# A change to a kernel

A Trainium2 kernel in Tile for eight cores. Each change is traced through the code before it is run; then its result is given, and at the end why.

## The inputs

From the reference program:

~~~python
kernel_name = 'mk_flamingo_gated_d1_seqx_r4_92b591'
~~~

The reference program's inputs, by name, type and shape, before any split over the cores:

~~~text
x: bfloat16 [8, 100, 1024]
ctx_4096: bfloat16 [8, 361, 1024]
g_xattn: bfloat16 [1]
g_ffn: bfloat16 [1]
L0_ffn_W_gate: bfloat16 [1024, 8]
L0_ffn_b_gate: bfloat16 [8]
L0_ffn_W_e: bfloat16 [8, 1024, 1024]
L0_ffn_b_e: bfloat16 [8, 1024]
~~~

## The kernel

This version passes the check below.

~~~python
from concourse import bass, mybir
from concourse.libnrt import get_dma_mask_from_physical, logical_to_physical_core_id, PhysicalAddress
from concourse.kernels.custom_comms.operand import DstId, remote_transfer
BF = mybir.dt.bfloat16
F32 = mybir.dt.float32
ALU = mybir.AluOpType
ACT = mybir.ActivationFunctionType
AX = mybir.AxisListType
ALL = ("core_a", "core_b", "hbm")
NT = 100
NK = 361
D = 1024
NE = 8
C = 64
KC = D // 128
KT = ((0, 128), (128, 128), (256, 105))
EPS = 1e-5
HH = D // 2
QS = ((0, 256), (256, 256))
EORD = (0, 2, 4, 6, 1, 3, 5, 7)
EARLY = 8
OVE = [mybir.EngineType.PE, mybir.EngineType.Activation, mybir.EngineType.DVE]
def input_shard_spec():
    return {
        "x": (ALL, None, None),
        "ctx_4096": (ALL, None, None),
        "L0_ffn_W_e": (None, None, "hbm"),
        "L0_ffn_b_e": (None, "hbm"),
    }
def _bits(mask, n, skip=0):
    e = [i for i in range(16) if mask >> i & 1][skip:skip + n]
    assert len(e) == n
    return sum(1 << i for i in e)
class Peers:
    def __init__(self, arm):
        self.rank = arm.logical % NE
        base = arm.logical - self.rank
        self.me = arm.pa
        self.pa = []
        for r in range(NE):
            ph = logical_to_physical_core_id(base + r, arm.pa.node_id, trn_type="TRN2")
            self.pa.append(PhysicalAddress.from_phys(ph))
        assert self.pa[self.rank].phys == arm.pa.phys, (self.pa[self.rank].phys, arm.pa.phys)
    def mask(self, r):
        return get_dma_mask_from_physical(self.me.phys, self.pa[r].phys)
    def id(self, r):
        return DstId(rid=self.pa[r].rid, pnc=self.pa[r].pnc)
def kernel(tc, ins, outs):
    nc = tc.nc
    x, ctx = ins["x"], ins["ctx_4096"]
    Wg, bg = ins["L0_ffn_W_gate"], ins["L0_ffn_b_gate"]
    We, be = ins["L0_ffn_W_e"], ins["L0_ffn_b_e"]
    gx, gf = ins["g_xattn"], ins["g_ffn"]
    out = outs[0]
    with (
        tc.sbuf_pool(name="sb", bufs=1) as sb,
        tc.psum_pool(name="ps", bufs=1) as ps,
    ):
        def T(shape, dt, name):
            return sb.tile(shape, dt, name=name)
        def pm(name="m"):
            return ps.tile([128, 512], F32, tag="m", bufs=4, name=name)
        def pa(shape, name, dt=BF):
            return ps.tile(shape, dt, tag="ta", bufs=2, name=name)
        def pd(shape, name, dt=BF):
            return ps.tile(shape, dt, tag="td", bufs=2, name=name)
        xn_m = T([NT, D], BF, "xn_m")
        pk_m = T([NT, 2, NE], BF, "pk_m")
        x1h = T([NT, 2, HH], F32, "x1h")
        og = [[T([NT, 4, 2, w], BF, f"og{q}{b}") for b in range(2)] for q, (o, w) in enumerate(QS)]
        with tc.collective(
            replica_groups=[list(range(NE))],
            shared_outs=[xn_m[:], pk_m[:], x1h[:]] + [g[:] for gs in og for g in gs], sems=8,
        ) as cc:
            s_xn, s_pk, s_x1 = cc.sems[0:3]
            s_g0 = cc.sems[3]
            s_g = [cc.sems[4:6], cc.sems[6:8]]
            with tc.manual_schedule(engines={mybir.EngineType.PE, mybir.EngineType.Activation, mybir.EngineType.DVE, mybir.EngineType.SP}):
                x_sb = T([NT, D], BF, "x_sb")
                ctx_sb = T([128, 3, D + 18], BF, "ctx_sb")
                w_sb = T([128, NE, KC, HH], BF, "w_sb")
                wg_sb = T([128, KC, 9], BF, "wg_sb")
                b_sb = T([128, NE, HH], BF, "b_sb")
                be_sb = T([128, HH], BF, "be_sb")
                sm = T([128, 16], BF, "sm")
                gate = T([1, 16], BF, "gate")
                ones = T([128, 512], BF, "ones")
                pk = T([NT, 2, NE], BF, "pk")
                wt = T([128, 1], F32, "wt")
                nc.vector.memset(wt[:], 0.0)
                nc.vector.memset(ones[:], 1.0)
                nc.vector.memset(wg_sb[:, :, 8:9], 1.0)
                nc.scalar.activation(wt[:], wt[:], ACT.Exp)
                nc.sync.dma_start(out=ctx_sb[:, 0, 0:D], in_=ctx[0, 0:128, :])
                nc.scalar.dma_start(out=x_sb[:], in_=x[0])
                for t, (o, n) in enumerate(KT):
                    if t:
                        nc.sync.dma_start(out=ctx_sb[:n, t, 0:D], in_=ctx[0, o:o + n, :])
                nc.sync.dma_start(out=wg_sb[:, :, 0:8], in_=Wg[:, :].rearrange("(p k) e -> p k e", k=KC))
                nc.sync.dma_start(out=sm[:, 0:1], in_=gx[:].unsqueeze(0).broadcast_to([128, 1]))
                nc.sync.dma_start(out=sm[:, 1:2], in_=gf[:].unsqueeze(0).broadcast_to([128, 1]))
                nc.sync.dma_start(out=sm[:, 8:16], in_=bg[:].unsqueeze(0).broadcast_to([128, NE]))
                def load_w(q, e):
                    o, w = QS[q]
                    nc.sync.dma_start(
                        out=w_sb[:, e, :, o:o + w], in_=We[e, :, o:o + w].rearrange("(p k) h -> p k h", k=KC)
                    )
                for e in EORD[:EARLY]:
                    load_w(0, e)
                def warm(n):
                    m = pd([128, 512], "warm", F32)
                    for _ in range(n):
                        nc.tensor.matmul(m[:], ones[:, 0:128], ones[:], start=True, stop=True)
                ident = T([128, 128], BF, "ident")
                upper = T([128, 128], BF, "upper")
                iot = T([NT, NE, C], BF, "iot")
                nc.gpsimd.affine_select(ident[:], ones[:, 0:128], pattern=[[1, 128]], compare_op=ALU.is_equal, fill=0.0, base=0, channel_multiplier=-1)
                nc.gpsimd.affine_select(upper[:], ones[:, 0:128], pattern=[[1, 128]], compare_op=ALU.is_gt, fill=0.0, base=0, channel_multiplier=-1)
                mhalf = T([128, 1], F32, "mhalf")
                nc.gpsimd.memset(mhalf[:], -0.5)
                nc.gpsimd.iota(iot[:], pattern=[[0, NE], [1, C]], base=-128, channel_multiplier=0, allow_small_or_imprecise_dtypes=True)
                tieb = T([NT, NE], F32, "tieb")
                nc.gpsimd.iota(tieb[:], pattern=[[1, NE]], base=0, channel_multiplier=0, allow_small_or_imprecise_dtypes=True)
                nc.gpsimd.memset(be_sb[:], 0.0)
                ctxT = T([128, KC, 384], BF, "ctxT")
                nc.gpsimd.tensor_copy(ctxT[:, :, NK:NK + NE], wg_sb[:, :, 0:8])
                def rstd(var, name):
                    r = T([NT, 1], F32, name)
                    nc.gpsimd.tensor_tensor(r[:], var, mhalf[:NT], op=ALU.pow)
                    return r
                xT = T([128, KC, NT], BF, "xT")
                NS = NK + NE
                A, S = pm("A"), pm("S")
                KA = 3
                def flip(dst, src, n, w):
                    v = src.rearrange("q (p k) -> q k p", k=KC)
                    ta = pa([128, KA, 128], "fa")
                    td = pd([128, KC - KA, 128], "fd")
                    for k in range(KC):
                        o = ta[:, k, 0:n] if k < KA else td[:, k - KA, 0:n]
                        nc.tensor.transpose(o, v[:, k], ident[:n, :n])
                    nc.scalar.copy(dst[:, 0:KA], ta[:, :, 0:n])
                    nc.vector.tensor_copy(dst[:, KA:KC], td[:, :, 0:n])
                def ctx_T(t):
                    o, n = KT[t]
                    flip(ctxT[:, :, o:o + n], ctx_sb[:n, t, 0:D], n, D)
                warm(4)
                ctx_T(0)
                flip(xT[:], x_sb[:], NT, D)
                ctx_T(1)
                ctx_T(2)
                G = pm("G")
                for t, (o, n) in enumerate(KT):
                    for k in range(KC):
                        nc.tensor.matmul(G[:n, 12 * t:12 * t + 9], ctxT[:, k, o:o + n], wg_sb[:, k], start=(k == 0), stop=(k == KC - 1))
                    if t == 1:
                        for k in range(KC):
                            nc.tensor.matmul(G[:NT, 56:57], xT[:, k], ones[:, 0:1], start=(k == 0), stop=(k == KC - 1))
                st = T([NT, 2, 6], F32, "st")
                nc.vector.bn_stats(st[:, 0], x_sb[:, 0:512])
                for t, (o, n) in enumerate(KT):
                    nc.vector.tensor_copy(ctx_sb[:n, t, D:D + 9], G[:n, 12 * t:12 * t + 9])
                for t, (o, n) in enumerate(KT):
                    nc.vector.tensor_tensor(ctx_sb[:n, t, D + 9:D + 18], G[:n, 12 * t:12 * t + 9], ctx_sb[:n, t, D:D + 9], op=ALU.subtract)
                nm = T([NT, 1], F32, "nm")
                nc.vector.tensor_scalar(nm[:], G[:NT, 56:57], -1.0 / D, None, op0=ALU.mult)
                nc.vector.bn_stats(st[:, 1], x_sb[:, 512:1024])
                mv = T([NT, 2], F32, "mv")
                nc.vector.bn_aggr(mv[:], st[:])
                ve = T([NT, 1], F32, "ve")
                nc.vector.tensor_scalar(ve[:], mv[:, 1:2], EPS, None, op0=ALU.add)
                rs = rstd(ve[:], "rs")
                def scores(k):
                    nc.tensor.matmul(A[:NT, 0:NS], xT[:, k], ctxT[:, k, 0:NS], start=(k == 0), stop=(k == KC - 1))
                for k in range(5):
                    scores(k)
                for t, (o, n) in enumerate(KT):
                    for v in range(2):
                        c_ = D + 8 + 9 * v
                        nc.tensor.matmul(S[:NT, o:o + n], ctx_sb[:n, t, c_:c_ + 1].broadcast_to([n, NT]), ident[:n, :n], start=(v == 0), stop=(v == 1))
                for k in range(5, KC):
                    scores(k)
                nmS = T([NT, NK], F32, "nmS")
                nc.scalar.activation(nmS[:], S[:NT, 0:NK], ACT.Copy, scale=nm[:])
                th = T([128, 2], F32, "th")
                nc.scalar.activation(th[:], sm[:, 0:2], ACT.Tanh)
                Ac = T([NT, NK], F32, "Ac")
                mx = T([NT, 1], F32, "mx")
                nc.vector.tensor_tensor_reduce(Ac[:], A[:NT, 0:NK], nmS[:], 1.0, -3.0e38, ALU.add, ALU.max, mx[:])
                nb = T([NT, 1], F32, "nb")
                nc.vector.scalar_tensor_tensor(nb[:], mx[:], -1.0, rs[:], op0=ALU.mult, op1=ALU.mult)
                P = T([NT, NK], BF, "P")
                Z = T([NT, 1], F32, "Z")
                nc.scalar.activation(P[:], Ac[:], ACT.Exp, bias=nb[:], scale=rs[:], accum_out=Z[:])
                for k in range(KC):
                    nc.tensor.matmul(G[:NT, 40:48], ones[:, :NT], wg_sb[:, k, 0:8], start=(k == 0), stop=(k == KC - 1))
                warm(4)
                xw = T([NT, NE], F32, "xw")
                sw = T([NT, NE], F32, "sw")
                t2h = T([128, 1], F32, "t2h")
                bb = T([NT, NE], F32, "bb")
                nc.vector.tensor_copy(xw[:], A[:NT, NK:NS])
                nc.vector.scalar_tensor_tensor(bb[:], tieb[:], -1e-6, sm[:NT, 8:16], op0=ALU.mult, op1=ALU.add)
                nc.vector.tensor_scalar(t2h[:], th[:, 1:2], 0.5, None, op0=ALU.mult)
                nc.vector.tensor_copy(sw[:], G[:NT, 40:48])
                PT = T([128, 3, NT], BF, "PT")
                tpa = pa([128, 2, NT], "PTa")
                tpd = pd([128, NT], "PTd")
                for t, (o, n) in enumerate(KT):
                    nc.tensor.transpose(tpa[:n, t] if t < 2 else tpd[:n], P[:, o:o + n], ident[:NT, :NT])
                warm(1)
                nc.scalar.copy(PT[:, 0:2], tpa[:])
                nc.vector.tensor_copy(PT[:KT[2][1], 2], tpd[:KT[2][1]])
                tz = T([NT, 1], F32, "tz")
                nc.vector.reciprocal(tz[:], Z[:])
                nc.vector.tensor_tensor(tz[:], tz[:], th[:NT, 0:1], op=ALU.mult)
                tzd = T([NT, 1], F32, "tzd")
                nc.vector.tensor_scalar(tzd[:], tz[:], 1.0 / D, None, op0=ALU.mult)
                x1 = T([NT, D], F32, "x1")
                sq = T([NT, D], BF, "sq")
                CH = ((0, 256), (256, 384), (640, 384))
                cps = []
                L = pm("L")
                def attend(o, w):
                    m = pm("c")
                    for t, (ko, n) in enumerate(KT):
                        nc.tensor.matmul(m[:NT, 0:w], PT[:n, t], ctx_sb[:n, t, o:o + w], start=(t == 0), stop=(t == 2))
                    cps.append(m)
                attend(*CH[0])
                for t, (o, n) in enumerate(KT):
                    for v in range(2):
                        nc.tensor.matmul(L[:NT, 0:9], PT[:n, t], ctx_sb[:n, t, D + 9 * v:D + 9 * v + 9], start=(t == 0 and v == 0), stop=(t == 2 and v == 1))
                attend(*CH[1])
                attend(*CH[2])
                warm(10)
                nm2 = T([NT, 1], F32, "nm2")
                m2 = T([NT, 1], F32, "m2")
                nm32 = T([NT, 1], F32, "nm32")
                vs = T([NT, 3], F32, "vs")
                for i, (o, w) in enumerate(CH):
                    hs = slice(o, o + w)
                    nc.vector.scalar_tensor_tensor(x1[:, hs], cps[i][:NT, 0:w], tz[:], x_sb[:, hs], op0=ALU.mult, op1=ALU.add)
                    if i == 0:
                        nc.vector.scalar_tensor_tensor(m2[:], L[:NT, 8:9], tzd[:], nm[:], op0=ALU.mult, op1=ALU.subtract)
                        nc.vector.tensor_scalar(nm32[:], m2[:], -1.0 / 32, None, op0=ALU.mult)
                    nc.scalar.activation(sq[:, hs], x1[:, hs], ACT.Square, bias=nm32[:], scale=1.0 / 32, accum_out=vs[:, i:i + 1])
                u = T([NT, NE], F32, "u")
                nc.vector.scalar_tensor_tensor(u[:], L[:NT, 0:8], tz[:], xw[:], op0=ALU.mult, op1=ALU.add)
                nc.vector.tensor_scalar(nm2[:], m2[:], -1.0, None, op0=ALU.mult)
                u2 = T([NT, NE], F32, "u2")
                nc.vector.scalar_tensor_tensor(u2[:], sw[:], nm2[:], u[:], op0=ALU.mult, op1=ALU.add)
                var2 = T([NT, 1], F32, "var2")
                v01 = T([NT, 1], F32, "v01")
                nc.vector.scalar_tensor_tensor(v01[:], vs[:, 0:1], EPS, vs[:, 1:2], op0=ALU.add, op1=ALU.add)
                nc.vector.tensor_tensor(var2[:], v01[:], vs[:, 2:3], op=ALU.add)
                rs2 = rstd(var2[:], "rs2")
                nmr = T([NT, 1], F32, "nmr")
                nc.vector.tensor_tensor(nmr[:], nm2[:], rs2[:], op=ALU.mult)
                xn = T([NT, D], BF, "xn")
                nc.scalar.activation(xn[:, 0:384], x1[:, 0:384], ACT.Identity, bias=nmr[:], scale=rs2[:])
                nc.scalar.activation(xn[:, 384:768], x1[:, 384:768], ACT.Identity, bias=nmr[:], scale=rs2[:])
                lg = T([NT, NE], F32, "lg")
                nc.vector.scalar_tensor_tensor(lg[:], u2[:], rs2[:], bb[:], op0=ALU.mult, op1=ALU.add)
                t8 = T([NT, NE], F32, "t8")
                nc.vector.max(t8[:], lg[:])
                msk = pk[:, 1]
                nc.vector.tensor_scalar(msk, lg[:], t8[:, 1:2], None, op0=ALU.is_ge)
                nc.tensor.matmul(L[:NT, 16:24], upper[:NT, :NT], msk, start=True, stop=True)
                warm(3)
                nc.vector.tensor_scalar(xn[:, 768:1024], x1[:, 768:1024], rs2[:], nmr[:], op0=ALU.mult, op1=ALU.add)
                pos = T([NT, NE], BF, "pos")
                nc.vector.scalar_tensor_tensor(pos[:], msk, -128.0, L[:NT, 16:24], op0=ALU.mult, op1=ALU.add)
                sel = [T([NT, NE, C], BF, "sel_o"), T([NT, NE, C], BF, "sel_m")]
                def make_sel(b, src, r, iot=iot, sel=sel):
                    v = lambda a: a.rearrange("q (j r) c -> q r j c", r=2)[:, r]
                    pr = src.rearrange("q (j r) -> q r j", r=2)[:, r]
                    nc.vector.tensor_tensor(v(sel[b][:]), v(iot[:]), pr.unsqueeze(2).broadcast_to([NT, 4, C]), op=ALU.is_equal)
                make_sel(0, pos[:], 0)
                pv = pk[:, 0].rearrange("q (j r) -> q j r", r=2)
                pov = pos[:].rearrange("q (j r) -> q j r", r=2)
                for r in range(2):
                    nc.vector.tensor_copy(pv[:, :, 1 - r], pov[:, :, r])
                make_sel(0, pos[:], 1)
                nc.sync.dma_start(out=gate[:], in_=pk[0:1, :, :].rearrange("q a e -> q (a e)"))
                nc.sync.dma_start(out=b_sb[:], in_=be[:, :].unsqueeze(0).broadcast_to([128, NE, HH]))
                nc.sync.dma_start(out=be_sb[0:NE], in_=be[:, :])
                for e in EORD[EARLY:]:
                    load_w(0, e)
                for q in range(1, len(QS)):
                    for e in EORD:
                        load_w(q, e)
                for arm in tc.SwitchCoreId([mybir.EngineType.Pool], n=512):
                    p = Peers(arm)
                    mate, hb = p.rank ^ 1, p.rank % 2
                    lo8, hi8 = _bits(p.mask(mate), 8), _bits(p.mask(mate), 8, 8)
                    def snd(sem, trs):
                        cc.remote_dma_fused([
                            remote_transfer(dst_ids=[p.id(r)], dma_engine_mask=m, remote_sem=sem.sem, src=s, dst=d)
                            for r, m, s, d in trs
                        ])
                    snd(s_xn, [(mate, lo8 | hi8, xn[:], xn_m[:])])
                    snd(s_pk, [(mate, lo8 | hi8, pk[:], pk_m[:])])
                    snd(s_x1, [
                        (p.rank, lo8, x1[:, HH * hb:HH * hb + HH], x1h[:, 0]),
                        (mate, hi8, x1[:, HH * (1 - hb):HH * (1 - hb) + HH], x1h[:, 1]),
                    ])
                xs = T([128, NE, KC, 128], BF, "xs")
                selT = T([128, 2, 4, NT], BF, "selT")
                mT = T([128, 2, NT], BF, "mT")
                nc.gpsimd.memset(mT[:], 0.0)
                def compact(b, g, kp, dve, sel=sel, xs=xs):
                    src = (xn, xn_m)[b]
                    v = src[:].rearrange("q (p k) -> q k p", k=KC)
                    si = g if b == 0 else 1 - g
                    off = 64 * si
                    sv = sel[b][:].rearrange("q (j r) c -> q r j c", r=2)[:, si]
                    xv_ = xs[:].rearrange("p (j r) k c -> p r k j c", r=2)[:, g]
                    m = pm("xsp")
                    for kk in range(2):
                        nc.tensor.matmul(m[:, 256 * kk:256 * kk + 256], v[:, 2 * kp + kk], sv, start=True, stop=True)
                    d = xv_[:, 2 * kp:2 * kp + 2, :, off:off + 64]
                    s = m[:].rearrange("p (k j c) -> p k j c", k=2, j=4)
                    if dve:
                        nc.vector.tensor_copy(d, s)
                    else:
                        nc.scalar.copy(d, s)
                def sel_T(b):
                    tp = pa([128, 5, NT], "selTp")
                    sv = sel[b][:].rearrange("q (j r) c -> q j (r c)", r=2)
                    for j in range(4):
                        nc.tensor.transpose(tp[:, j], sv[:, j], ident[:NT, :NT])
                    nc.tensor.transpose(tp[:NE, 4], msk if b == 0 else pk_m[:, 1], ident[:NT, :NT])
                    nc.scalar.copy(selT[:, b], tp[:, 0:4])
                    nc.scalar.copy(mT[:NE, b], tp[:NE, 4])
                z = T([128, 2, 4, HH], BF, "z")
                osb = [[T([NT, w], BF, f"osb{q}{b}") for b in range(2)] for q, (o, w) in enumerate(QS)]
                def ffn(q, e):
                    o, w = QS[q]
                    m = pm("y")
                    for k in range(KC):
                        nc.tensor.matmul(m[:, 0:w], xs[:, e, k], w_sb[:, e, k, o:o + w], start=(k == 0), stop=(k == KC - 1))
                    for i in range(2):
                        b = i if e % 2 == 0 else 1 - i
                        r = slice(64 * i, 64 * i + 64)
                        nc.vector.scalar_tensor_tensor(
                            z[r, b, e // 2, o:o + w], b_sb[r, e, o:o + w], -1.0, m[r, 0:w], op0=ALU.mult, op1=ALU.max
                        )
                def combine(q):
                    o, w = QS[q]
                    ms = [pm("o"), pm("o")]
                    for b in range(2):
                        nc.tensor.matmul(ms[b][:NT, 0:w], mT[:, b], be_sb[:, o:o + w], start=True, stop=False)
                        for j in range(3):
                            nc.tensor.matmul(ms[b][:NT, 0:w], selT[:, b, j], z[:, b, j, o:o + w], start=False, stop=False)
                    for b in range(2):
                        nc.tensor.matmul(ms[b][:NT, 0:w], selT[:, b, 3], z[:, b, 3, o:o + w], start=False, stop=True)
                        nc.vector.scalar_tensor_tensor(
                            osb[q][b][:], ms[b][:NT, 0:w], t2h[:NT], x1h[:, b, o:o + w], op0=ALU.mult, op1=ALU.add
                        )
                iot2 = T([NT, NE, C], BF, "iot2")
                nc.gpsimd.iota(iot2[:], pattern=[[0, NE], [1, C]], base=-128 + C, channel_multiplier=0, allow_small_or_imprecise_dtypes=True)
                sel2 = [T([NT, NE, C], BF, "sel2_o"), T([NT, NE, C], BF, "sel2_m")]
                xs2 = T([128, NE, KC, 128], BF, "xs2")
                z2 = T([128, 2, 4, HH], BF, "z2")
                selT2 = T([128, 2, 4, NT], BF, "selT2")
                def overflow():
                    for b, p_ in ((0, pos[:]), (1, pk_m[:, 0])):
                        for r in range(2):
                            make_sel(b, p_, r, iot2, sel2)
                        for g in range(2):
                            for kp in range(4):
                                compact(b, g, kp, kp % 2 == 1, sel2, xs2)
                        tp = pa([128, 4, NT], "selTp2")
                        sv = sel2[b][:].rearrange("q (j r) c -> q j (r c)", r=2)
                        for j in range(4):
                            nc.tensor.transpose(tp[:, j], sv[:, j], ident[:NT, :NT])
                        nc.scalar.copy(selT2[:, b], tp[:])
                    for e in range(NE):
                        m = pm("y2")
                        for k in range(KC):
                            nc.tensor.matmul(m[:], xs2[:, e, k], w_sb[:, e, k], start=(k == 0), stop=(k == KC - 1))
                        t = T([128, HH], F32, f"t2_{e}")
                        nc.vector.tensor_tensor(t[:], m[:], b_sb[:, e], op=ALU.add)
                        for i in range(2):
                            b = i if e % 2 == 0 else 1 - i
                            r = slice(64 * i, 64 * i + 64)
                            nc.vector.tensor_scalar(z2[r, b, e // 2], t[r], 0.0, None, op0=ALU.max)
                    for b in range(2):
                        m = pm("o2")
                        for j in range(4):
                            nc.tensor.matmul(m[:NT], selT2[:, b, j], z2[:, b, j], start=(j == 0), stop=(j == 3))
                        nc.vector.scalar_tensor_tensor(x1h[:, b], m[:NT], t2h[:NT], x1h[:, b], op0=ALU.mult, op1=ALU.add)
                for kp in range(4):
                    compact(0, 0, kp, kp == 1)
                warm(2)
                cc.wait_inc(s_pk, 16, acquire=[pk_m[:]])
                cc.wait_inc(s_xn, 16, acquire=[xn_m[:]])
                make_sel(1, pk_m[:, 0], 1)
                for kp in range(4):
                    compact(1, 0, kp, kp % 2 == 0)
                make_sel(1, pk_m[:, 0], 0)
                compact(0, 1, 0, False)
                compact(0, 1, 1, True)
                cn = pd([128, 16], "cn", F32)
                nc.tensor.matmul(cn[:, 0:8], ones[:NT, 0:128], msk, start=True, stop=True)
                nc.tensor.matmul(cn[:, 8:16], ones[:NT, 0:128], pk_m[:, 1], start=True, stop=True)
                cmx = T([128, 1], F32, "cmx")
                nc.vector.reduce_max(cmx[:], cn[:], axis=AX.X)
                flg = T([128, 1], mybir.dt.int32, "flg")
                nc.vector.tensor_scalar(flg[:], cmx[:], float(C), None, op0=ALU.is_gt)
                ffn(0, EORD[0])
                compact(0, 1, 2, False)
                compact(0, 1, 3, False)
                compact(1, 1, 0, False)
                ffn(0, EORD[1])
                compact(1, 1, 1, True)
                compact(1, 1, 2, False)
                compact(1, 1, 3, False)
                ffn(0, EORD[2])
                sel_T(0)
                ffn(0, EORD[3])
                sel_T(1)
                cc.wait_inc(s_x1, 16, acquire=[x1h[:]])
                for e in EORD[4:]:
                    ffn(0, e)
                ov = nc.values_load(flg[0:1, 0:1], engines=OVE, min_val=0, max_val=1)
                with tc.If(ov > 0):
                    overflow()
                ffn(1, EORD[0])
                combine(0)
                for e in EORD[1:]:
                    ffn(1, e)
                combine(1)
            def og_ap(o, w, b, s0, n, bp):
                base = out[:, :, :]
                NB = NT * D
                off, st = (0, NB + HH) if b == 0 else (HH, NB - HH)
                return bass.AP(base.tensor, base.offset + 2 * s0 * NB + off + bp * st + o, [[D, NT], [2 * NB, n], [1, w]])
            for arm in tc.SwitchCoreId([mybir.EngineType.Pool, mybir.EngineType.SP, mybir.EngineType.Activation], n=512):
                p = Peers(arm)
                hb, s4, far = p.rank % 2, p.rank // 2, p.rank // 4
                m0 = p.mask(0)
                for q in range(2):
                    for b in range(2):
                        cc.remote_dma_fused([
                            remote_transfer(dst_ids=[p.id(0)], dma_engine_mask=m0,
                                            remote_sem=(s_g[b][far] if q else s_g0).sem, src=osb[q][b][:],
                                            dst=og[q][b][:, s4, b ^ hb])
                        ])
                if p.rank == 0:
                    o, w = QS[0]
                    cc.wait_inc(s_g0, 2 * (4 * 16 + 4 * 8), acquire=[g[:] for g in og[0]])
                    for b in range(2):
                        for bp in range(2):
                            nc.sync.dma_start(out=og_ap(o, w, b, 0, 4, bp), in_=og[0][b][:, :, bp])
                    o, w = QS[1]
                    q0, q1 = nc.sync, nc.scalar
                    for b in range(2):
                        cc.wait_inc(s_g[b][0], 4 * 16, acquire=[og[1][b][:, 0:2]])
                        cc.wait_inc(s_g[b][1], 4 * 8, acquire=[og[1][b][:, 2:4]])
                        for bp in range(2):
                            (q0, q1)[bp].dma_start(out=og_ap(o, w, b, 0, 4, bp), in_=og[1][b][:, :, bp])
~~~

## The check

Each version is built for the chip and then run in the instruction-level simulator with its race detector on. The run must end, and the outputs must be finite and agree with the reference within bounds. A version can fail by a data race, a semaphore race, a deadlock, NaN or inf, wrong values, a read of memory that it has not written, or a refusal by the build. The simulator fills memory that was never written with NaN and refuses most reads of bytes that still belong to an earlier tile. Tile gives a tile its slot at its first write; tiles of one tag take their slots in the order in which the code first writes them, while other ready work may be reordered; a deadlock over slots is found when the kernel is built.

## Change 1, to the kernel above

~~~diff
--- before.py
+++ after.py
@@ -16,9 +16,9 @@
 KT = ((0, 128), (128, 128), (256, 105))
 EPS = 1e-5
 HH = D // 2
-QS = ((0, 256), (256, 256))
+QS = ((0, 384), (384, 128))
 EORD = (0, 2, 4, 6, 1, 3, 5, 7)
-EARLY = 8
+EARLY = 5
 OVE = [mybir.EngineType.PE, mybir.EngineType.Activation, mybir.EngineType.DVE]
 def input_shard_spec():
     return {
@@ -67,14 +67,18 @@
         xn_m = T([NT, D], BF, "xn_m")
         pk_m = T([NT, 2, NE], BF, "pk_m")
         x1h = T([NT, 2, HH], F32, "x1h")
-        og = [[T([NT, 4, 2, w], BF, f"og{q}{b}") for b in range(2)] for q, (o, w) in enumerate(QS)]
+        W0, W1 = QS[0][1], QS[1][1]
+        og = [T([NT, 4, 2, W0], BF, f"og0{b}") for b in range(2)]
+        og1 = T([NT, NE, 2, W1], BF, "og1")
         with tc.collective(
             replica_groups=[list(range(NE))],
-            shared_outs=[xn_m[:], pk_m[:], x1h[:]] + [g[:] for gs in og for g in gs], sems=8,
+            shared_outs=[xn_m[:], pk_m[:], x1h[:]] + [g[:] for g in og] + [og1[:]], sems=6,
         ) as cc:
             s_xn, s_pk, s_x1 = cc.sems[0:3]
             s_g0 = cc.sems[3]
-            s_g = [cc.sems[4:6], cc.sems[6:8]]
+            s_g1 = cc.sems[4:6]
+            odd = nc.sync.partition_id() % 2
+            src_off = [odd * W1, W0 - odd * W0]
             with tc.manual_schedule(engines={mybir.EngineType.PE, mybir.EngineType.Activation, mybir.EngineType.DVE, mybir.EngineType.SP}):
                 x_sb = T([NT, D], BF, "x_sb")
                 ctx_sb = T([128, 3, D + 18], BF, "ctx_sb")
@@ -89,6 +93,7 @@
                 wt = T([128, 1], F32, "wt")
                 nc.vector.memset(wt[:], 0.0)
                 nc.vector.memset(ones[:], 1.0)
+                nc.gpsimd.memset(be_sb[:], 0.0)
                 nc.vector.memset(wg_sb[:, :, 8:9], 1.0)
                 nc.scalar.activation(wt[:], wt[:], ACT.Exp)
                 nc.sync.dma_start(out=ctx_sb[:, 0, 0:D], in_=ctx[0, 0:128, :])
@@ -100,10 +105,13 @@
                 nc.sync.dma_start(out=sm[:, 0:1], in_=gx[:].unsqueeze(0).broadcast_to([128, 1]))
                 nc.sync.dma_start(out=sm[:, 1:2], in_=gf[:].unsqueeze(0).broadcast_to([128, 1]))
                 nc.sync.dma_start(out=sm[:, 8:16], in_=bg[:].unsqueeze(0).broadcast_to([128, NE]))
+                for q, (o, w) in enumerate(QS):
+                    nc.sync.dma_start(out=be_sb[0:NE, o:o + w], in_=be[:, bass.ds(src_off[q], w)])
                 def load_w(q, e):
                     o, w = QS[q]
                     nc.sync.dma_start(
-                        out=w_sb[:, e, :, o:o + w], in_=We[e, :, o:o + w].rearrange("(p k) h -> p k h", k=KC)
+                        out=w_sb[:, e, :, o:o + w],
+                        in_=We[e, :, bass.ds(src_off[q], w)].rearrange("(p k) h -> p k h", k=KC),
                     )
                 for e in EORD[:EARLY]:
                     load_w(0, e)
@@ -111,17 +119,22 @@
                     m = pd([128, 512], "warm", F32)
                     for _ in range(n):
                         nc.tensor.matmul(m[:], ones[:, 0:128], ones[:], start=True, stop=True)
+                def bcast(e, dve=False):
+                    m = pd([128, 512], "bb", F32)
+                    nc.tensor.matmul(m[:], ident[:, e:e + 1].broadcast_to([128, 128]), be_sb[:], start=True, stop=True)
+                    (nc.vector.tensor_copy if dve else nc.scalar.copy)(b_sb[:, e], m[:])
                 ident = T([128, 128], BF, "ident")
                 upper = T([128, 128], BF, "upper")
                 iot = T([NT, NE, C], BF, "iot")
                 nc.gpsimd.affine_select(ident[:], ones[:, 0:128], pattern=[[1, 128]], compare_op=ALU.is_equal, fill=0.0, base=0, channel_multiplier=-1)
                 nc.gpsimd.affine_select(upper[:], ones[:, 0:128], pattern=[[1, 128]], compare_op=ALU.is_gt, fill=0.0, base=0, channel_multiplier=-1)
+                negc = T([128, 1], F32, "negc")
+                nc.gpsimd.memset(negc[:], -float(C))
                 mhalf = T([128, 1], F32, "mhalf")
                 nc.gpsimd.memset(mhalf[:], -0.5)
                 nc.gpsimd.iota(iot[:], pattern=[[0, NE], [1, C]], base=-128, channel_multiplier=0, allow_small_or_imprecise_dtypes=True)
                 tieb = T([NT, NE], F32, "tieb")
                 nc.gpsimd.iota(tieb[:], pattern=[[1, NE]], base=0, channel_multiplier=0, allow_small_or_imprecise_dtypes=True)
-                nc.gpsimd.memset(be_sb[:], 0.0)
                 ctxT = T([128, KC, 384], BF, "ctxT")
                 nc.gpsimd.tensor_copy(ctxT[:, :, NK:NK + NE], wg_sb[:, :, 0:8])
                 def rstd(var, name):
@@ -180,21 +193,22 @@
                         nc.tensor.matmul(S[:NT, o:o + n], ctx_sb[:n, t, c_:c_ + 1].broadcast_to([n, NT]), ident[:n, :n], start=(v == 0), stop=(v == 1))
                 for k in range(5, KC):
                     scores(k)
+                th = T([128, 2], F32, "th")
+                nc.scalar.activation(th[:], sm[:, 0:2], ACT.Tanh)
                 nmS = T([NT, NK], F32, "nmS")
                 nc.scalar.activation(nmS[:], S[:NT, 0:NK], ACT.Copy, scale=nm[:])
-                th = T([128, 2], F32, "th")
-                nc.scalar.activation(th[:], sm[:, 0:2], ACT.Tanh)
                 Ac = T([NT, NK], F32, "Ac")
                 mx = T([NT, 1], F32, "mx")
                 nc.vector.tensor_tensor_reduce(Ac[:], A[:NT, 0:NK], nmS[:], 1.0, -3.0e38, ALU.add, ALU.max, mx[:])
                 nb = T([NT, 1], F32, "nb")
                 nc.vector.scalar_tensor_tensor(nb[:], mx[:], -1.0, rs[:], op0=ALU.mult, op1=ALU.mult)
+                for k in range(KC):
+                    nc.tensor.matmul(G[:NT, 40:48], ones[:, :NT], wg_sb[:, k, 0:8], start=(k == 0), stop=(k == KC - 1))
+                bcast(0)
                 P = T([NT, NK], BF, "P")
                 Z = T([NT, 1], F32, "Z")
                 nc.scalar.activation(P[:], Ac[:], ACT.Exp, bias=nb[:], scale=rs[:], accum_out=Z[:])
-                for k in range(KC):
-                    nc.tensor.matmul(G[:NT, 40:48], ones[:, :NT], wg_sb[:, k, 0:8], start=(k == 0), stop=(k == KC - 1))
-                warm(4)
+                warm(3)
                 xw = T([NT, NE], F32, "xw")
                 sw = T([NT, NE], F32, "sw")
                 t2h = T([128, 1], F32, "t2h")
@@ -232,7 +246,6 @@
                         nc.tensor.matmul(L[:NT, 0:9], PT[:n, t], ctx_sb[:n, t, D + 9 * v:D + 9 * v + 9], start=(t == 0 and v == 0), stop=(t == 2 and v == 1))
                 attend(*CH[1])
                 attend(*CH[2])
-                warm(10)
                 nm2 = T([NT, 1], F32, "nm2")
                 m2 = T([NT, 1], F32, "m2")
                 nm32 = T([NT, 1], F32, "nm32")
@@ -244,6 +257,9 @@
                         nc.vector.scalar_tensor_tensor(m2[:], L[:NT, 8:9], tzd[:], nm[:], op0=ALU.mult, op1=ALU.subtract)
                         nc.vector.tensor_scalar(nm32[:], m2[:], -1.0 / 32, None, op0=ALU.mult)
                     nc.scalar.activation(sq[:, hs], x1[:, hs], ACT.Square, bias=nm32[:], scale=1.0 / 32, accum_out=vs[:, i:i + 1])
+                warm(5)
+                bcast(2)
+                warm(4)
                 u = T([NT, NE], F32, "u")
                 nc.vector.scalar_tensor_tensor(u[:], L[:NT, 0:8], tz[:], xw[:], op0=ALU.mult, op1=ALU.add)
                 nc.vector.tensor_scalar(nm2[:], m2[:], -1.0, None, op0=ALU.mult)
@@ -257,8 +273,8 @@
                 nmr = T([NT, 1], F32, "nmr")
                 nc.vector.tensor_tensor(nmr[:], nm2[:], rs2[:], op=ALU.mult)
                 xn = T([NT, D], BF, "xn")
-                nc.scalar.activation(xn[:, 0:384], x1[:, 0:384], ACT.Identity, bias=nmr[:], scale=rs2[:])
-                nc.scalar.activation(xn[:, 384:768], x1[:, 384:768], ACT.Identity, bias=nmr[:], scale=rs2[:])
+                nc.scalar.activation(xn[:, 0:512], x1[:, 0:512], ACT.Identity, bias=nmr[:], scale=rs2[:])
+                nc.gpsimd.tensor_scalar(xn[:, 512:768], x1[:, 512:768], rs2[:], nmr[:], op0=ALU.mult, op1=ALU.add)
                 lg = T([NT, NE], F32, "lg")
                 nc.vector.scalar_tensor_tensor(lg[:], u2[:], rs2[:], bb[:], op0=ALU.mult, op1=ALU.add)
                 t8 = T([NT, NE], F32, "t8")
@@ -266,24 +282,25 @@
                 msk = pk[:, 1]
                 nc.vector.tensor_scalar(msk, lg[:], t8[:, 1:2], None, op0=ALU.is_ge)
                 nc.tensor.matmul(L[:NT, 16:24], upper[:NT, :NT], msk, start=True, stop=True)
-                warm(3)
+                warm(1)
+                bcast(4)
+                bcast(6)
                 nc.vector.tensor_scalar(xn[:, 768:1024], x1[:, 768:1024], rs2[:], nmr[:], op0=ALU.mult, op1=ALU.add)
                 pos = T([NT, NE], BF, "pos")
                 nc.vector.scalar_tensor_tensor(pos[:], msk, -128.0, L[:NT, 16:24], op0=ALU.mult, op1=ALU.add)
                 sel = [T([NT, NE, C], BF, "sel_o"), T([NT, NE, C], BF, "sel_m")]
-                def make_sel(b, src, r, iot=iot, sel=sel):
-                    v = lambda a: a.rearrange("q (j r) c -> q r j c", r=2)[:, r]
-                    pr = src.rearrange("q (j r) -> q r j", r=2)[:, r]
-                    nc.vector.tensor_tensor(v(sel[b][:]), v(iot[:]), pr.unsqueeze(2).broadcast_to([NT, 4, C]), op=ALU.is_equal)
-                make_sel(0, pos[:], 0)
+                def make_sel(b, src, g, jh, iot=iot, sel=sel):
+                    r = g if b == 0 else 1 - g
+                    v = lambda a: a.rearrange("q (j r) c -> q r j c", r=2)[:, r, 2 * jh:2 * jh + 2]
+                    pr = src.rearrange("q (j r) -> q r j", r=2)[:, r, 2 * jh:2 * jh + 2]
+                    nc.vector.tensor_tensor(v(sel[b][:]), v(iot[:]), pr.unsqueeze(2).broadcast_to([NT, 2, C]), op=ALU.is_equal)
+                make_sel(0, pos[:], 0, 0)
                 pv = pk[:, 0].rearrange("q (j r) -> q j r", r=2)
                 pov = pos[:].rearrange("q (j r) -> q j r", r=2)
                 for r in range(2):
                     nc.vector.tensor_copy(pv[:, :, 1 - r], pov[:, :, r])
-                make_sel(0, pos[:], 1)
+                make_sel(0, pos[:], 0, 1)
                 nc.sync.dma_start(out=gate[:], in_=pk[0:1, :, :].rearrange("q a e -> q (a e)"))
-                nc.sync.dma_start(out=b_sb[:], in_=be[:, :].unsqueeze(0).broadcast_to([128, NE, HH]))
-                nc.sync.dma_start(out=be_sb[0:NE], in_=be[:, :])
                 for e in EORD[EARLY:]:
                     load_w(0, e)
                 for q in range(1, len(QS)):
@@ -300,26 +317,29 @@
                         ])
                     snd(s_xn, [(mate, lo8 | hi8, xn[:], xn_m[:])])
                     snd(s_pk, [(mate, lo8 | hi8, pk[:], pk_m[:])])
+                    cols = lambda h: ((HH * h + W1 * h, 0, W0), (HH * h + W0 * (1 - h), W0, W1))
+                    lo = [_bits(p.mask(mate), 4, 4 * i) for i in range(4)]
                     snd(s_x1, [
-                        (p.rank, lo8, x1[:, HH * hb:HH * hb + HH], x1h[:, 0]),
-                        (mate, hi8, x1[:, HH * (1 - hb):HH * (1 - hb) + HH], x1h[:, 1]),
+                        (r, lo[2 * b + i], x1[:, g:g + w], x1h[:, b, o:o + w])
+                        for b, (r, h) in enumerate(((p.rank, hb), (mate, 1 - hb)))
+                        for i, (g, o, w) in enumerate(cols(h))
                     ])
                 xs = T([128, NE, KC, 128], BF, "xs")
                 selT = T([128, 2, 4, NT], BF, "selT")
                 mT = T([128, 2, NT], BF, "mT")
                 nc.gpsimd.memset(mT[:], 0.0)
-                def compact(b, g, kp, dve, sel=sel, xs=xs):
+                def compact(b, g, jh, kq, dve, sel=sel, xs=xs):
                     src = (xn, xn_m)[b]
                     v = src[:].rearrange("q (p k) -> q k p", k=KC)
                     si = g if b == 0 else 1 - g
                     off = 64 * si
-                    sv = sel[b][:].rearrange("q (j r) c -> q r j c", r=2)[:, si]
+                    sv = sel[b][:].rearrange("q (j r) c -> q r j c", r=2)[:, si, 2 * jh:2 * jh + 2]
                     xv_ = xs[:].rearrange("p (j r) k c -> p r k j c", r=2)[:, g]
                     m = pm("xsp")
-                    for kk in range(2):
-                        nc.tensor.matmul(m[:, 256 * kk:256 * kk + 256], v[:, 2 * kp + kk], sv, start=True, stop=True)
-                    d = xv_[:, 2 * kp:2 * kp + 2, :, off:off + 64]
-                    s = m[:].rearrange("p (k j c) -> p k j c", k=2, j=4)
+                    for kk in range(4):
+                        nc.tensor.matmul(m[:, 128 * kk:128 * kk + 128], v[:, 4 * kq + kk], sv, start=True, stop=True)
+                    d = xv_[:, 4 * kq:4 * kq + 4, 2 * jh:2 * jh + 2, off:off + 64]
+                    s = m[:].rearrange("p (k j c) -> p k j c", k=4, j=2)
                     if dve:
                         nc.vector.tensor_copy(d, s)
                     else:
@@ -333,29 +353,47 @@
                     nc.scalar.copy(selT[:, b], tp[:, 0:4])
                     nc.scalar.copy(mT[:NE, b], tp[:NE, 4])
                 z = T([128, 2, 4, HH], BF, "z")
-                osb = [[T([NT, w], BF, f"osb{q}{b}") for b in range(2)] for q, (o, w) in enumerate(QS)]
-                def ffn(q, e):
+                osb = [T([NT, W0], BF, f"osb0{b}") for b in range(2)]
+                osb1 = [T([NT, W1], BF, f"osb1{b}") for b in range(2)]
+                def mm(q, e):
                     o, w = QS[q]
                     m = pm("y")
                     for k in range(KC):
                         nc.tensor.matmul(m[:, 0:w], xs[:, e, k], w_sb[:, e, k, o:o + w], start=(k == 0), stop=(k == KC - 1))
+                    return m
+                def relu(q, e, m):
+                    o, w = QS[q]
                     for i in range(2):
                         b = i if e % 2 == 0 else 1 - i
                         r = slice(64 * i, 64 * i + 64)
                         nc.vector.scalar_tensor_tensor(
                             z[r, b, e // 2, o:o + w], b_sb[r, e, o:o + w], -1.0, m[r, 0:w], op0=ALU.mult, op1=ALU.max
                         )
-                def combine(q):
-                    o, w = QS[q]
+                def ffn(q, e):
+                    relu(q, e, mm(q, e))
+                def add_bias(b):
+                    m = pm("ob")
+                    nc.tensor.matmul(m[:NT], mT[:, b], be_sb[:], start=True, stop=True)
+                    nc.vector.scalar_tensor_tensor(x1h[:, b], m[:NT], t2h[:NT], x1h[:, b], op0=ALU.mult, op1=ALU.add)
+                def combine0():
                     ms = [pm("o"), pm("o")]
                     for b in range(2):
-                        nc.tensor.matmul(ms[b][:NT, 0:w], mT[:, b], be_sb[:, o:o + w], start=True, stop=False)
                         for j in range(3):
-                            nc.tensor.matmul(ms[b][:NT, 0:w], selT[:, b, j], z[:, b, j, o:o + w], start=False, stop=False)
+                            nc.tensor.matmul(ms[b][:NT, 0:W0], selT[:, b, j], z[:, b, j, 0:W0], start=(j == 0), stop=False)
                     for b in range(2):
-                        nc.tensor.matmul(ms[b][:NT, 0:w], selT[:, b, 3], z[:, b, 3, o:o + w], start=False, stop=True)
+                        nc.tensor.matmul(ms[b][:NT, 0:W0], selT[:, b, 3], z[:, b, 3, 0:W0], start=False, stop=True)
                         nc.vector.scalar_tensor_tensor(
-                            osb[q][b][:], ms[b][:NT, 0:w], t2h[:NT], x1h[:, b, o:o + w], op0=ALU.mult, op1=ALU.add
+                            osb[b][:], ms[b][:NT, 0:W0], t2h[:NT], x1h[:, b, 0:W0], op0=ALU.mult, op1=ALU.add
+                        )
+                def combine1():
+                    ms = [pm("o"), pm("o")]
+                    for b in range(2):
+                        for j in range(3):
+                            nc.tensor.matmul(ms[b][:NT, 0:W1], selT[:, b, j], z[:, b, j, W0:HH], start=(j == 0), stop=False)
+                    for b in range(2):
+                        nc.tensor.matmul(ms[b][:NT, 0:W1], selT[:, b, 3], z[:, b, 3, W0:HH], start=False, stop=True)
+                        nc.vector.scalar_tensor_tensor(
+                            osb1[b][:], ms[b][:NT, 0:W1], t2h[:NT], x1h[:, b, W0:HH], op0=ALU.mult, op1=ALU.add
                         )
                 iot2 = T([NT, NE, C], BF, "iot2")
                 nc.gpsimd.iota(iot2[:], pattern=[[0, NE], [1, C]], base=-128 + C, channel_multiplier=0, allow_small_or_imprecise_dtypes=True)
@@ -365,11 +403,13 @@
                 selT2 = T([128, 2, 4, NT], BF, "selT2")
                 def overflow():
                     for b, p_ in ((0, pos[:]), (1, pk_m[:, 0])):
-                        for r in range(2):
-                            make_sel(b, p_, r, iot2, sel2)
                         for g in range(2):
-                            for kp in range(4):
-                                compact(b, g, kp, kp % 2 == 1, sel2, xs2)
+                            for jh in range(2):
+                                make_sel(b, p_, g, jh, iot2, sel2)
+                        for g in range(2):
+                            for jh in range(2):
+                                for kq in range(2):
+                                    compact(b, g, jh, kq, kq == 1, sel2, xs2)
                         tp = pa([128, 4, NT], "selTp2")
                         sv = sel2[b][:].rearrange("q (j r) c -> q j (r c)", r=2)
                         for j in range(4):
@@ -390,73 +430,87 @@
                         for j in range(4):
                             nc.tensor.matmul(m[:NT], selT2[:, b, j], z2[:, b, j], start=(j == 0), stop=(j == 3))
                         nc.vector.scalar_tensor_tensor(x1h[:, b], m[:NT], t2h[:NT], x1h[:, b], op0=ALU.mult, op1=ALU.add)
-                for kp in range(4):
-                    compact(0, 0, kp, kp == 1)
-                warm(2)
+                def two(b, g, jh):
+                    compact(b, g, jh, 0, False)
+                    compact(b, g, jh, 1, True)
+                two(0, 0, 0)
+                make_sel(0, pos[:], 1, 0)
+                make_sel(0, pos[:], 1, 1)
+                two(0, 0, 1)
+                warm(1)
                 cc.wait_inc(s_pk, 16, acquire=[pk_m[:]])
                 cc.wait_inc(s_xn, 16, acquire=[xn_m[:]])
-                make_sel(1, pk_m[:, 0], 1)
-                for kp in range(4):
-                    compact(1, 0, kp, kp % 2 == 0)
-                make_sel(1, pk_m[:, 0], 0)
-                compact(0, 1, 0, False)
-                compact(0, 1, 1, True)
+                make_sel(1, pk_m[:, 0], 0, 0)
+                two(1, 0, 0)
                 cn = pd([128, 16], "cn", F32)
                 nc.tensor.matmul(cn[:, 0:8], ones[:NT, 0:128], msk, start=True, stop=True)
                 nc.tensor.matmul(cn[:, 8:16], ones[:NT, 0:128], pk_m[:, 1], start=True, stop=True)
-                cmx = T([128, 1], F32, "cmx")
-                nc.vector.reduce_max(cmx[:], cn[:], axis=AX.X)
-                flg = T([128, 1], mybir.dt.int32, "flg")
-                nc.vector.tensor_scalar(flg[:], cmx[:], float(C), None, op0=ALU.is_gt)
-                ffn(0, EORD[0])
-                compact(0, 1, 2, False)
-                compact(0, 1, 3, False)
-                compact(1, 1, 0, False)
+                make_sel(1, pk_m[:, 0], 0, 1)
+                m = mm(0, EORD[0])
+                two(1, 0, 1)
+                make_sel(1, pk_m[:, 0], 1, 0)
+                make_sel(1, pk_m[:, 0], 1, 1)
+                relu(0, EORD[0], m)
+                cmx = T([128, 16], F32, "cmx")
+                flg = T([128, 1], F32, "flg")
+                nc.scalar.activation(cmx[:], cn[:], ACT.Relu, bias=negc[:], accum_out=flg[:])
+                bcast(1)
                 ffn(0, EORD[1])
-                compact(1, 1, 1, True)
-                compact(1, 1, 2, False)
-                compact(1, 1, 3, False)
+                two(0, 1, 0)
+                sel_T(0)
                 ffn(0, EORD[2])
-                sel_T(0)
+                two(1, 1, 0)
+                bcast(3)
                 ffn(0, EORD[3])
+                two(0, 1, 1)
+                bcast(5)
+                ffn(0, EORD[4])
+                two(1, 1, 1)
+                bcast(7)
                 sel_T(1)
-                cc.wait_inc(s_x1, 16, acquire=[x1h[:]])
-                for e in EORD[4:]:
-                    ffn(0, e)
-                ov = nc.values_load(flg[0:1, 0:1], engines=OVE, min_val=0, max_val=1)
+                cc.wait_inc(s_x1, 8, acquire=[x1h[:]])
+                m = mm(0, EORD[5])
+                ov = nc.values_load(flg[0:1, 0:1].bitcast(mybir.dt.int32), engines=OVE, min_val=0)
                 with tc.If(ov > 0):
                     overflow()
+                relu(0, EORD[5], m)
+                ffn(0, EORD[6])
+                add_bias(0)
+                ffn(0, EORD[7])
+                add_bias(1)
                 ffn(1, EORD[0])
-                combine(0)
+                combine0()
                 for e in EORD[1:]:
                     ffn(1, e)
-                combine(1)
-            def og_ap(o, w, b, s0, n, bp):
-                base = out[:, :, :]
-                NB = NT * D
-                off, st = (0, NB + HH) if b == 0 else (HH, NB - HH)
-                return bass.AP(base.tensor, base.offset + 2 * s0 * NB + off + bp * st + o, [[D, NT], [2 * NB, n], [1, w]])
+                combine1()
+            NB = NT * D
+            base = out[:, :, :]
+            def out0(b, bp):
+                hb_ = bp if b == 0 else 1 - bp
+                return bass.AP(base.tensor, base.offset + bp * NB + (HH + W1) * hb_, [[D, NT], [2 * NB, 4], [1, W0]])
+            def out1(dd):
+                return out[4 * dd:4 * dd + 4, :, W0:W0 + 2 * W1].rearrange("b q h -> q b h")
             for arm in tc.SwitchCoreId([mybir.EngineType.Pool, mybir.EngineType.SP, mybir.EngineType.Activation], n=512):
                 p = Peers(arm)
                 hb, s4, far = p.rank % 2, p.rank // 2, p.rank // 4
                 m0 = p.mask(0)
-                for q in range(2):
-                    for b in range(2):
-                        cc.remote_dma_fused([
-                            remote_transfer(dst_ids=[p.id(0)], dma_engine_mask=m0,
-                                            remote_sem=(s_g[b][far] if q else s_g0).sem, src=osb[q][b][:],
-                                            dst=og[q][b][:, s4, b ^ hb])
-                        ])
+                for b in range(2):
+                    cc.remote_dma_fused([
+                        remote_transfer(dst_ids=[p.id(0)], dma_engine_mask=m0, remote_sem=s_g0.sem,
+                                        src=osb[b][:], dst=og[b][:, s4, b ^ hb])
+                    ])
+                for b in range(2):
+                    cc.remote_dma_fused([
+                        remote_transfer(dst_ids=[p.id(0)], dma_engine_mask=m0, remote_sem=s_g1[far].sem,
+                                        src=osb1[b][:], dst=og1[:, p.rank ^ b, hb])
+                    ])
                 if p.rank == 0:
-                    o, w = QS[0]
-                    cc.wait_inc(s_g0, 2 * (4 * 16 + 4 * 8), acquire=[g[:] for g in og[0]])
+                    cc.wait_inc(s_g0, 2 * (4 * 16 + 4 * 8), acquire=[g[:] for g in og])
                     for b in range(2):
                         for bp in range(2):
-                            nc.sync.dma_start(out=og_ap(o, w, b, 0, 4, bp), in_=og[0][b][:, :, bp])
-                    o, w = QS[1]
-                    q0, q1 = nc.sync, nc.scalar
-                    for b in range(2):
-                        cc.wait_inc(s_g[b][0], 4 * 16, acquire=[og[1][b][:, 0:2]])
-                        cc.wait_inc(s_g[b][1], 4 * 8, acquire=[og[1][b][:, 2:4]])
-                        for bp in range(2):
-                            (q0, q1)[bp].dma_start(out=og_ap(o, w, b, 0, 4, bp), in_=og[1][b][:, :, bp])
+                            nc.sync.dma_start(out=out0(b, bp), in_=og[b][:, :, bp])
+                    for dd in range(2):
+                        cc.wait_inc(s_g1[dd], 2 * 4 * (8 if dd else 16), acquire=[og1[:, 4 * dd:4 * dd + 4]])
+                        (nc.scalar if dd else nc.sync).dma_start(
+                            out=out1(dd), in_=og1[:, 4 * dd:4 * dd + 4].rearrange("q b r h -> q b (r h)")
+                        )
~~~

### Trace

1. Hunks in order.
   - QS becomes (0,384),(384,128), and EARLY becomes 5.
   - `og` is now two 384-wide tiles, plus one `og1`. Semaphores drop to 6. `odd` and `src_off` are new.
   - The memset of `be_sb` moves earlier and its load is split. Weight loads use `bass.ds`.
   - `bcast` (tag td) replaces the broadcast DMA of `b_sb`. `negc` is new.
   - The Tanh moves up, and the warm calls change.
   - Part of `xn` goes to GpSimd.
   - `make_sel` and `compact` are split by `jh`.
   - The `s_x1` send becomes four transfers on four engines each.
   - `mm`/`relu`, `add_bias`, `combine0` and `combine1` are new. `flg` becomes fp32.
   - `cc.wait_inc(s_x1, 16` becomes 8.
   - The gather is rewritten.

2. Columns. For an even core, `src_off` is [0, 384]; for an odd core it is [128, 0]. The ends are 384 and 512 for even, 512 and 128 for odd, all inside the local 512. `cols(0)` gives global 0..384 and 384..512. `cols(1)` gives 640..1024 and 512..640. `out0` starts at (512+128)*hb_, that is 0 or 640, and `out1` covers 384..640. These agree with the weight and bias columns.

3. Gather. `dst=og1[:, p.rank ^ b, hb]` puts batch rank^b in half hb, which fits `"q b r h -> q b (r h)"`. Ranks 0..3 fill batches 0..3. Four senders, two transfers each and 16 engines give 128, equal to `2 * 4 * 16`. The far group gives 64, equal to `2 * 4 * 8`. `s_g0` keeps 192. Exact.

4. Bias. Are the rows of `be_sb` above 8 defined before `bcast(0)`? `nc.gpsimd.memset(be_sb[:], 0.0)` covers all 128, then the two loads fill rows 0..7. Tile orders these overlapping writes. `ident[:, e:e + 1]` broadcast picks row e onto every partition, 512 fp32 in one bank. Every `b_sb` row precedes its `relu`: 0, 2, 4, 6 are made early; `bcast(1)`, (3), (5), (7) come before experts 1, 3, 5, 7.

5. Bias sum. `relu` leaves max(m, -b) = relu(m+b) - b. `add_bias` adds t2h times mask times `be` into `x1h`, both calls before `combine0`. The algebra holds where the If is not taken.

6. Selection and `xs`. For b=1, g=0, r is 1, and `compact` uses the same si=1. Expert 0 needs (0,0,0) and (1,0,0), both before `m = mm(0, EORD[0])`. Experts 4 and 6 need jh=1 of g=0, done before `ffn(0, EORD[2])`. Experts 1 and 3 need `two(0, 1, 0)` and `two(1, 1, 0)`, done before EORD[4]. Experts 5 and 7 need jh=1 of g=1, done before `ffn(0, EORD[6])`. In `compact`, four matmuls of 128 columns fill 512 and match the (k=4, j=2, c=64) view.

7. PSUM slots. Does holding `m` across `two(1, 0, 1)` block tag m? One held tile plus two compact tiles make three of four slots. Across the If, `overflow()` cycles through the other three. On td, `cn` is held while no other td tile is written before its Relu; `bcast(1)` takes the second slot. Banks total 4+2+2=8. No cycle appears.

8. Operands. GpSimd's `tensor_scalar` on `xn[:, 512:768]` has SBUF operands only, which suits the Trainium skill's rule that GpSimd cannot touch PSUM. `negc` is written by a memset. `flg` is the sum of Relu(count-64); a positive fp32 has positive int32 bits, so `ov > 0` keeps its meaning.

9. Space. `og` plus `og1` is 12288+4096 = 16384 bytes a partition, the same as the four earlier tiles. Other growth is small.

10. The `s_x1` count. What does one transfer add at its destination? Passing lines fix it: `s_xn` on `lo8 | hi8` is waited for at 16, and the old `s_x1` with 8 engines from the core itself and 8 from the mate was also waited for at 16. `s_g0` counts 16 for near and 8 for far senders. So the increment is one for each engine in the mask.

11. The new send uses `lo = [_bits(p.mask(mate), 4, 4 * i) for i in range(4)]`. For r = p.rank it uses lo[0] and lo[1], 4+4 = 8. For the mate it uses lo[2] and lo[3], another 8. Each core therefore receives 8 from itself and 8 from its mate, 16 in all. The printed wait is `cc.wait_inc(s_x1, 8, acquire=[x1h[:]])`.

12. Could a fused send post only once for transfers sharing a destination and semaphore? The body of `remote_dma_fused` is left out. The masks are disjoint, and the Trainium skill on DMA says engines finish independently, with each participating engine's last descriptor posting its own increment. Per-engine counting then makes 8 reachable by the core's own eight, by the mate's eight, or by a mixture.

13. Consequence. `add_bias(0)` reads `x1h[:, 0]` and `add_bias(1)` reads `x1h[:, 1]`, both written by those transfers. No later wait on `s_x1` exists. Eight increments from either source release the wait, and the rest arrive unordered with it. In time the data has probably landed long before, so values may be right in practice; the detector judges by ordering. The later reads of `x1h` are also unordered with the remaining writes.

14. Weighing. Columns, gather counts, bias order, slots and operands close. The wait of 8 against 16 expected increments is the fault left, present on every schedule as an ambiguous wait. The first report should be a semaphore race, with a data race on `x1h` behind it. The doubt is the unseen counting of fused transfers that share a destination.

Verdict before the run: it fails with a semaphore race (chance of passing: 24 in 100).

### Result

The version deadlocked.

~~~text
concourse.bass_interp.DeadlockException: Deadlock detected!
Tile xsp_2197 (needed by I-2192, BassTileConditionalBlock from kernel.py::474) is waiting for a slot of tag 'm' of pool 'ps' (bufs=4); only 1 of that tag's slots is held (by y_2175), but this control-flow block can't start until as many are free as its body uses.
If the tiles on a line above must be live at the same time, raise bufs= for their tag or give some of them another tag.
Core 0, ins I-2425, InstTensorScalarPtr from kernel.py::369 deadlocked waiting for instruction I-2192, BassTileConditionalBlock from kernel.py::474 to start in instruction I-2425
Core 0, ins I-2426, InstTensorScalarPtr from kernel.py::369 deadlocked waiting for instruction I-2425, InstTensorScalarPtr from kernel.py::369 to start in instruction I-2426
Core 0, ins I-2428, InstMatmult from kernel.py::362 deadlocked waiting for instruction I-2420, InstMatmult from kernel.py::431 to start in instruction I-2428
Core 0, ins I-2428, InstMatmult from kernel.py::362 deadlocked waiting for instruction I-2192, BassTileConditionalBlock from kernel.py::474 to start in instruction I-2428
Core 0, ins I-2429, InstMatmult from kernel.py::362 deadlocked waiting for instruction I-2420, InstMatmult from kernel.py::431 to start in instruction I-2429
Core 0, ins I-2429, InstMatmult from kernel.py::362 deadlocked waiting for instruction I-2428, InstMatmult from kernel.py::362 to start in instruction I-2429
Core 0, ins I-2430, InstMatmult from kernel.py::362 deadlocked waiting for instruction I-2429, InstMatmult from kernel.py::362 to start in instruction I-2430
Core 0, ins I-2431, InstMatmult from kernel.py::362 deadlocked waiting for ins
~~~

## Trying a fix

The message, cut at its end, says the conditional block I-2192 cannot start while `y_2175` holds one slot of tag `m`, bufs=4. The change's `m = mm(0, EORD[5])` takes that slot before `with tc.If(ov > 0)`. Its readers, I-2425 and I-2426, are the two operations of `relu(0, EORD[5], m)` after the block. The block cycles through more than four `pm` tiles, so it waits for all four slots; `relu` waits for the block. Step 7's three remaining slots do not suffice. The repair can end the tile before the block; moving `relu` there keeps the `mm`/`relu` split, four buffers and eight banks. The other held `m` crosses no block. The separate undercount of steps 10 to 13 is mended too: each core receives 8 increments from itself and 8 from its mate, hence 16.

~~~diff
--- before.py
+++ after.py
@@ -469,10 +469,10 @@
                 bcast(7)
                 sel_T(1)
-                cc.wait_inc(s_x1, 8, acquire=[x1h[:]])
+                cc.wait_inc(s_x1, 16, acquire=[x1h[:]])
                 m = mm(0, EORD[5])
+                relu(0, EORD[5], m)
                 ov = nc.values_load(flg[0:1, 0:1].bitcast(mybir.dt.int32), engines=OVE, min_val=0)
                 with tc.If(ov > 0):
                     overflow()
-                relu(0, EORD[5], m)
                 ffn(0, EORD[6])
                 add_bias(0)
~~~

With `relu` before the block, no `m` tile remains live across it, so all four slots can become free. `bcast(5)` already precedes that `relu`, and no memory is added. The main risk is the count: the masks give 4+4 from the core and 4+4 from its mate, but the body of `remote_dma_fused` is left out. If it posts fewer for transfers sharing a destination, a wait for 16 never ends. Disjoint engines make 16 likelier. Chance of passing: 62 in 100.

The patched version passed the check.

The run confirms that the deadlock is gone with both edits of the patch in; it was a check, not a chip run. `EORD[5]` is expert 3, so the bias row that the moved `relu` reads is made by `bcast(3)`, which also precedes it. The patch cures the fault for the check. It gives up queueing that `relu` behind the block, so the tile no longer spans the If. The pass fits the count of 16, which the forecast doubted because the body of `remote_dma_fused` is left out, but neither edit was run alone, and a wait for 8 was never simulated.

## Why change 1 failed

The deciding rule is the message's own: the block "can't start until as many are free as its body uses". `overflow()` draws 16 `xsp`, 8 `y2` and 2 `o2` tiles from four slots, so it needs all four free at its start. In the first kernel the If drew as many, but each earlier `ffn` read its tile before the block, so no `m` tile was live across it.

The count is separate and no run reported it. An increment by a remote DMA that a wait did not count is safe only when it is ordered after the wait or after the increments that were counted; with 16 arriving, a wait for 8 orders the rest after neither.

On a chip. The build stops while the instructions are being ordered, so no program exists and nothing reaches a chip.

The trace in hindsight. Step 7 went wrong. It closed with "`overflow()` cycles through the other three", assuming that the body would recycle slots around the held tile as straight-line code does. Tile schedules an If as a discrete unit that cannot interleave with outside instructions, so the body's need had to be compared with the slots free at its start. The printed order `mm`, `tc.If`, `relu` showed a tile live across the block. Step 14 then counted slots as closed.

Steps 10 and 11 hold: four transfers on 4 engines each bring 16 increments to a core. The patched version waits for 16 and passes. What the 8 would have caused was not run, because the build stopped first. Step 14 ranked it first, although a slot cycle found in the build comes earlier.

To carry over. When a change leaves a pool tile live across a `tc.If`, compare the slots of that tag that the body uses with those free when the block starts; a body that draws more tiles of the tag than `bufs`, as this one does, can need every slot free.
